# A change to a kernel

A Trainium2 kernel in raw Bass. Each change is traced through the code before it is run; then its result is given, and at the end why.

## The inputs

The reference program's inputs, by name, type and shape:

~~~text
x: float32 [4, 1024, 512]
cond_1024: float32 [4, 512]
itok_BxS_2_50255: int32 [4, 1024]
L0_cond_Wq1: float32 [512, 512]
L0_cond_bq1: float32 [512]
L0_cond_Wq2: float32 [512, 512]
L0_cond_bq2: float32 [512]
L0_cond_Wk1: float32 [512, 512]
L0_cond_bk1: float32 [512]
L0_cond_Wk2: float32 [512, 512]
L0_cond_bk2: float32 [512]
L0_cond_Wv: float32 [1024, 512]
L0_cond_bv: float32 [512]
L0_cond_alpha: float32 []
L1_cond_time_maa_k: float32 [512]
L1_cond_time_maa_r: float32 [512]
L1_cond_w_recept: float32 [512, 512]
L1_cond_w_key: float32 [16, 512, 1024]
L1_cond_w_value: float32 [16, 1024, 512]
~~~

## The kernel

This version passes the check below. Parts that the changes do not touch are left out, as marked.

~~~python
from contextlib import ExitStack
import concourse.bass as bass
from concourse import mybir
F32 = mybir.dt.float32
F32R = mybir.dt.float32r
I32 = mybir.dt.int32
U32 = mybir.dt.uint32
ACT = mybir.ActivationFunctionType
ALU = mybir.AluOpType
AX = mybir.AxisListType
P = 128
HASH_PRIME = 5099
MIN_CAPACITY = 4
def build(nc, A):
    B, S, D = A["x"].shape
    E, _, F = A["w_key"].shape
    N = B * S
    CAP = max(MIN_CAPACITY, N // E)
    DC = D // P
    J = S // P
    JH = J // 2
    SH = S // 2
    FC = F // P
    CT = CAP // P
    NT = B * J
    SCALE = 1.0 / float(D) ** 0.5
    RAW = 4
    UNITS = 8
    KU = UNITS // 2
    RES = 4
    assert (D, J, FC, CT, E) == (512, 8, 8, 2, 16)
    xk_dram = nc.dram_tensor("xk_slots", (2 * N, D), F32, kind="Internal").ap()
    y_dram = nc.dram_tensor("y_slots", (N + 1, D), F32, kind="Internal").ap()
    shift_dram = nc.dram_tensor("shifted", (B, P + 1, D), F32, kind="Internal").ap()
    crow_dram = nc.dram_tensor("cond_rows", (B, D), F32, kind="Internal").ap()
# ... lines 36 to 39 left out
    with ExitStack() as ctx:
        def sem(name):
            return ctx.enter_context(nc.semaphore(name))
        def alloc(stack):
            return lambda name, shape, dt: stack.enter_context(nc.sbuf_tensor(name, shape, dt))
# ... lines 45 to 116 left out
        with ExitStack() as room:
# ... lines 118 to 121 left out
            with ExitStack() as inner:
                sbf = alloc(inner)
                xrT_hi = sbf("xrT_hi", [P, 2, D], F32R)
                xrT_lo = sbf("xrT_lo", [P, 2, D], F32R)
            with ExitStack() as inner:
                wr_raw = alloc(inner)("wr_raw", [P, DC, D], F32)
            xe_hi = sbm("xe_hi", [P, DC, CAP], F32R)
# ... lines 129 to 131 left out
            xrow = sbm("xrow", [P, CT, D], F32)
            with ExitStack() as inner:
                xr = alloc(inner)("xr", [P, 2, D], F32)
            relu = sbm("relu", [P, 2, CAP], F32)
            hsq = sbm("hsq", [P, 2, CAP], F32)
# ... lines 137 to 139 left out
            gate_early = sbm("gate_early", [P, 3, D], F32)
        with ExitStack() as room:
            sbf = alloc(room)
            y_got = sbf("y_got", [P, J, D], F32)
            res = sbf("res", [P, RES, D], F32)
            gate = sbf("gate", [P, J, D], F32)
        ps = ctx.enter_context(nc.psum_tensor("ps", [P, 8, 512], F32))
# ... lines 147 to 149 left out
        def tr_bank(n):
            return ps[:, 2 + n % 3, :]
        def out_bank(n):
            return ps[:, 6 + n % 2, :]
        ld_wq, ld_wk, ld_x, ld_wv2, ld_wv1 = (sem(n) for n in ("ld_wq", "ld_wk", "ld_x", "ld_wv2", "ld_wv1"))
        ld_tok, ld_small, ld_x1, ld_brow, ld_wr, ld_before = (
            sem(n) for n in ("ld_tok", "ld_small", "ld_x1", "ld_brow", "ld_wr", "ld_before"))
        ld_raw = [sem(f"ld_raw{i}") for i in range(RAW)]
        ld_xrow = sem("ld_xrow")
        consts_ok, own_ok, tot_ok, earlier_done, index_ok = (
            sem(n) for n in ("consts_ok", "own_ok", "tot_ok", "earlier_done", "index_ok"))
        misc_done, misc_ok = sem("misc_done"), sem("misc_ok")
        mean_ok, wv_hi_ok, wv_lo_ok, crow_ok, crow_stored = (
            sem(n) for n in ("mean_ok", "wv_hi_ok", "wv_lo_ok", "crow_ok", "crow_stored"))
        zeroed, zero_row, cond_rows = sem("zeroed"), sem("zero_row"), sem("cond_rows")
        tr_done, tr_hi, tr_lo = sem("tr_done"), sem("tr_hi"), sem("tr_lo")
        out_done, out_hi, out_free = sem("out_done"), sem("out_hi"), sem("out_free")
        s_done, max_done, exp_done = sem("s_done"), sem("max_done"), sem("exp_done")
        row_done, row_ok, x1_ok = sem("row_done"), sem("row_ok"), sem("x1_ok")
        shift_out, shift_in = sem("shift_out"), sem("shift_in")
        scattered = [sem(f"scattered{i}") for i in range(2)]
        t_done, t_hi, t_lo = sem("t_done"), sem("t_hi"), sem("t_lo")
        v_used, w_hi, w_lo = sem("v_used"), sem("w_hi"), sem("w_lo")
        h_done, relu_ok, h_hi_ok, h_lo_ok = sem("h_done"), sem("relu_ok"), sem("h_hi_ok"), sem("h_lo_ok")
        y_done, y_copied = sem("y_done"), sem("y_copied")
        y_stored = [sem(f"y_stored{i}") for i in range(CT)]
        xr_ok, g_t_done, g_t_hi, g_t_lo = sem("xr_ok"), sem("g_t_done"), sem("g_t_hi"), sem("g_t_lo")
        g_done, gate_ok, res_ok = sem("g_done"), sem("gate_ok"), sem("res_ok")
        y_here = [sem(f"y_here{i}") for i in range(J)]
        stored = [sem(f"stored{i}") for i in range(RES)]
        settled = sem("settled")
        dve_chain, pool_chain = sem("dve_chain"), sem("pool_chain")
        inv_ok, xr_sub, xr_mul = sem("inv_ok"), sem("xr_sub"), sem("xr_mul")
        vsum_step, xk_step, idx_copied, hsq_ok, scaled, scaled_even = (
            sem(n) for n in ("vsum_step", "xk_step", "idx_copied", "hsq_ok", "scaled", "scaled_even"))
        TR0, OUT0, HI0 = 8, 6, 4
        def TR(b, k):
            return TR0 + (8 + 2 * J) * b + k
        def OUT(b, k):
            return OUT0 + 24 * b + k
        def PV(b, i):
            return OUT(b, 12 + i if i < 3 else 16 + i)
        def HI(b, k):
            return HI0 + 16 * b + k
        def W(e, u):
            return UNITS * e + u
        def MT(e, g):
            return DC + 2 * e + g
        def half(p):
            return 1 - p
        def query(i):
            return (i + JH) % J
        EARLY = 3
        def gate_tile(b, k):
            return k if not isinstance(b, int) or b else (1, 2, 3, 0, 4, 5, 6, 7)[k]
        def gate_at(b, k):
            return gate_early[:, k, :] if isinstance(b, int) and b == 0 and k < EARLY else gate[:, k, :]
        def tile(b, j):
            return x1[:, bass.ds((b * J + j) * D, D)]
        def batch_of(view, b):
            return view[b] if isinstance(b, int) else view[bass.ds(b, 1)].rearrange("a p n -> (a p) n")
        block = ctx.enter_context(nc.Block())
        @block.sync
        def _(sp):
            x_in_flat = x_in[:].rearrange("p j d -> p (j d)")
            sp.dma_start(wq_raw[:], A["Wq2"].rearrange("(c p) e -> p c e", p=P)).then_inc(ld_wq, 16)
            sp.dma_start(wk_raw[:], A["Wk2"].rearrange("(c p) e -> p c e", p=P)).then_inc(ld_wk, 16)
            sp.dma_start(x_in_flat, x_v[0][:, half(0) * JH * D:(half(0) + 1) * JH * D]).then_inc(ld_x, 16)
            sp.dma_start(wv1_raw[:], A["Wv"][0:D, :].rearrange("(c p) e -> p c e", p=P)).then_inc(ld_wv1, 16)
            def load_half(b, p, after):
                h = half(p)
                sp.wait_ge(tr_done, after + 1)
                sp.dma_start(x_in_flat, batch_of(x_v, b)[:, h * JH * D:(h + 1) * JH * D]).then_inc(ld_x, 16)
            def load_residual(b):
                sp.dma_start(x1[:, bass.ds(b * J * D, J * D)], batch_of(x_v, b)).then_inc(ld_x1, 16)
            def load_row(b):
                sp.dma_start(b_row[:], crow_dram[bass.ds(b, 1), :].partition_broadcast(P)).then_inc(ld_brow, 16)
            load_half(0, 1, TR(0, 3))
            sp.dma_start(wv2_raw[:], A["Wv"][D:2 * D, :].rearrange("(c p) e -> p c e", p=P)).then_inc(ld_wv2, 16)
            sp.wait_ge(crow_ok, 1)
# ... lines 230 to 236 left out
            sp.dma_start(xk_dram[0:N, :].rearrange("(p r) d -> p r d", p=P),
                         dx[:].unsqueeze(1).broadcast_to((P, N // P, D))).then_inc(zeroed, 16)
            def batch_loads(b, last):
                load_half(b, 1, TR(b, 3))
                if not last:
                    load_half(b + 1, 0, TR(b, 7))
                sp.wait_ge(ld_x1, 16 * b)
                load_residual(b)
                sp.wait_ge(x1_ok, J * b)
                load_row(b)
            with sp.Fori(1, B - 1) as b:
                batch_loads(b, False)
            batch_loads(B - 1, True)
            def load_unit(e, u):
                if u < KU:
                    src = wkey_v[bass.ds(e, 1), :, :, u * CAP:(u + 1) * CAP].rearrange("a p c f -> (a p) c f")
                    dst = w_raw[:, u % RAW, :].rearrange("p (c f) -> p c f", c=DC)
                else:
                    v = 2 * (u - KU)
                    src = wval_v[bass.ds(e, 1), :, v:v + 2, :].rearrange("a p k d -> (a p) k d")
                    dst = w_raw[:, u % RAW, :].rearrange("p (k d) -> p k d", k=2)
                sp.dma_start(dst, src).then_inc(ld_raw[u % RAW], 16)
            def load_rows(e):
                sp.dma_start(xrow[:], xk_dram[bass.ds(e * CAP, CAP), :].rearrange("(t p) d -> p t d", p=P)
                             ).then_inc(ld_xrow, 16)
            sp.wait_ge(out_done, OUT(B - 1, 18) + 1)
            for u in range(RAW):
                load_unit(0, u)
            sp.wait_ge(tr_done, TR(B - 1, 23) + 1)
            sp.dma_start(wr_raw[:], A["w_recept"].rearrange("(c p) d -> p c d", p=P)).then_inc(ld_wr, 16)
            for q in scattered:
                sp.wait_ge(q, 16 * NT // 2)
            load_rows(0)
            def load_before(b):
                sp.dma_start(x_before[:], batch_of(shift_dram[:, 0:P, :], b)).then_inc(ld_before, 16)
            load_before(0)
            def expert_loads(e, first, last):
                for u in range(RAW if first else 0, UNITS):
                    sp.wait_ge(w_lo, W(e, u) - RAW + 1)
                    load_unit(e, u)
                if not last:
                    sp.wait_ge(t_done, MT(e, 1) + 1)
                    load_rows(e + 1)
            expert_loads(0, True, False)
            with sp.Fori(1, E - 1) as e:
                expert_loads(e, False, False)
            expert_loads(E - 1, False, True)
            def batch_results(b, last):
                for k in range(J):
                    j = gate_tile(b, k)
                    sp.wait_ge(res_ok, b * J + k + 1)
                    sp.dma_start(batch_of(out_v, b)[:, j * D:(j + 1) * D], res[:, k % RES, :]
                                 ).then_inc(stored[k % RES], 16)
                    if j == 0 and not last:
                        load_before(b + 1)
            batch_results(0, False)
            with sp.Fori(1, B - 1) as b:
                batch_results(b, False)
            batch_results(B - 1, True)
            for q in stored:
                sp.wait_ge(q, 16 * NT // RES)
        @block.scalar
        def _(act):
            def hi(out, in_, done, bias=0.0, scale=1.0, func=ACT.Copy):
                nc.scalar.activation(out, in_, func, bias=bias, scale=scale).then_inc(done, 1)
            def tr_split(n, out):
                act.wait_ge(tr_done, n + 1)
                hi(out, tr_bank(n), tr_hi)
            act.dma_start(tok[:].rearrange("p (b j) -> p b j", b=B),
                          A["tok"].rearrange("b (p j) -> p b j", p=P)).then_inc(ld_tok, 16)
            for dst, src in ((bq4[:], A["bq2"].rearrange("(c p) -> c p", p=P)),
                             (cond4[:], A["cond"]),
                             (bv4[:], A["bv"].rearrange("(a d) -> a d", a=1).partition_broadcast(B)),
                             (alpha[:], A["alpha"].rearrange("(a d) -> a d", a=1).partition_broadcast(P)),
                             (mk_row[:], A["mk"].rearrange("(a d) -> a d", a=1).partition_broadcast(P)),
                             (mr_row[:], A["mr"].rearrange("(a d) -> a d", a=1).partition_broadcast(P))):
                act.dma_start(dst, src).then_inc(ld_small, 16)
            for k in range(2 * DC):
                tr_split(k, (wqT_hi, wkT_hi)[k // DC][:, k % DC, :])
            def x_split(b, p):
                h = half(p)
                for c in range(DC):
                    act.wait_ge(tr_done, TR(b, DC * p + c) + 1)
                    hi(xT_hi[:, c, h * SH:(h + 1) * SH], tr_bank(TR0 + DC * p + c), tr_hi)
# ... lines 321 to 328 left out
            def z_split(b, k0):
                for c in range(DC):
                    act.wait_ge(out_done, OUT(b, k0 + c) + 1)
                    hi(z_hi[:, c, :], out_bank(OUT0 + k0 + c), out_hi, bias=u_col[:, c, 0:1], func=ACT.Identity)
            def batch(b, first):
                if not first:
                    x_split(b, 0)
                x_split(b, 1)
# ... lines 337 to 343 left out
                for i in range(J):
# ... lines 345 to 347 left out
                    if i == 0:
                        for j in range(J):
                            act.wait_ge(out_done, OUT(b, DC + j) + 1)
                            if j == 0:
                                act.wait_ge(vsum_step, (2 * J - 1) * b)
                                if first:
                                    act.wait_ge(crow_stored, 16)
                            hi(v_hi[:, j, :], out_bank(OUT0 + DC + j), out_hi)
                    for g in range(2):
                        act.wait_ge(tr_done, TR(b, 8 + 2 * i + g) + 1)
                        hi(pT_hi[:, JH * g:JH * (g + 1), :].rearrange("p a n -> p (a n)"),
                           tr_bank(TR0 + 8 + 2 * i + g), tr_hi)
                    if i == JH - 1:
                        z_split(b, 15)
            batch(0, True)
            with act.Fori(1, B) as b:
                batch(b, False)
            def unit_split(e, u, first):
                act.wait_ge(ld_raw[u % RAW], 16 * (2 * e + u // RAW + 1))
                if first:
                    act.wait_ge(tr_done, TR(B - 1, 23) + 1)
                else:
                    if u < KU:
                        act.wait_ge(h_done, FC * (e - 1) + 2 * u + 2)
                    elif u < UNITS - 1:
                        act.wait_ge(v_used, (KU - 1) * (e - 1) + u - KU + 1)
                    else:
                        act.wait_ge(y_done, CT * e)
                hi(wu_hi[:, u, :], w_raw[:, u % RAW, :], w_hi)
            def rows_split(e):
                for g in range(2):
                    act.wait_ge(t_done, MT(e, g) + 1)
                    hi(xe_hi[:, 2 * g:2 * g + 2, :].rearrange("p a n -> p (a n)"), ps[:, g, :], t_hi)
            def copy_y_half(e, t):
                act.wait_ge(y_done, CT * e + t + 1)
                act.wait_ge(y_stored[t], 16 * e)
                nc.scalar.activation(y_out[:, t, :], ps[:, 6 + t, :], ACT.Copy).then_inc(y_copied, 1)
            def copy_y(e):
                for t in range(CT):
                    copy_y_half(e, t)
            def hidden(e, first):
                for f in range(FC):
                    act.wait_ge(h_done, FC * e + f + 1)
                    if not (first and f < 2):
                        act.wait_ge(h_lo_ok, FC * e + f - 1)
                    nc.scalar.activation(relu[:, f % 2, :], ps[:, 2 + f % 4, 0:CAP], ACT.Relu).then_inc(relu_ok, 1)
                    act.wait_ge(relu_ok, FC * e + f + 1)
                    nc.scalar.activation(h_hi[:, f, :], relu[:, f % 2, :], ACT.Square).then_inc(h_hi_ok, 1)
                    if f % 2:
                        unit_split(e, KU + f // 2, first)
            def gate_split(n, k, first):
                act.wait_ge(g_t_done, n + 1)
                if not (first and k < 2):
                    act.wait_ge(g_done, n - 1)
                hi(xrT_hi[:, k % 2, :], ps[:, k % 2, :], g_t_hi)
            def sigmoid(b, k, first):
                n = b * J + k
                act.wait_ge(g_done, n + 1)
                if not first:
                    act.wait_ge(res_ok, n - J + 1)
                nc.scalar.activation(gate_at(b, k), ps[:, 6 + k % 2, :], ACT.Sigmoid).then_inc(gate_ok, 1)
            for u in range(KU):
                unit_split(0, u, True)
            act.wait_ge(vsum_step, (2 * J - 1) * B)
            for g in range(DC):
                act.wait_ge(t_done, g + 1)
                hi(wrT_hi[:, g, :], ps[:, g % 2, :], t_hi)
            gate_split(0, 0, True)
            for k in range(1, EARLY):
                gate_split(k, k, True)
                sigmoid(0, k - 1, True)
            sigmoid(0, EARLY - 1, True)
            rows_split(0)
            hidden(0, True)
            with act.Fori(1, E) as e:
                rows_split(e)
                for u in range(KU):
                    unit_split(e, u, False)
                copy_y(e - 1)
                hidden(e, False)
            copy_y_half(E - 1, 0)
            gate_split(EARLY, EARLY, True)
            copy_y_half(E - 1, 1)
            for k in range(EARLY + 1, J):
                gate_split(k, k, True)
                sigmoid(0, k - 1, True)
            with act.Fori(1, B) as b:
                for k in range(J):
                    gate_split(b * J + k, k, False)
                    if k:
                        sigmoid(b, k - 1, False)
                    else:
                        sigmoid(b - 1, J - 1, False)
            sigmoid(B - 1, J - 1, False)
        @block.vector
        def _(dve):
            chain = [0]
            def link(op):
                chain[0] += 1
                op.then_inc(dve_chain, 1)
                dve.wait_ge(dve_chain, chain[0])
            tt, ts, stt = nc.vector.tensor_tensor, nc.vector.tensor_scalar, nc.vector.scalar_tensor_tensor
            def lo(out, in_, hi_part, done):
                tt(out, in_, hi_part.bitcast(F32), ALU.subtract).then_inc(done, 1)
            for k in range(2 * DC):
                dve.wait_ge(tr_hi, k + 1)
                lo((wqT_lo, wkT_lo)[k // DC][:, k % DC, :], tr_bank(k), (wqT_hi, wkT_hi)[k // DC][:, k % DC, :], tr_lo)
            def x_split(b, p):
                h = half(p)
                for c in range(DC):
                    dve.wait_ge(tr_hi, TR(b, DC * p + c) + 1)
                    lo(xT_lo[:, c, h * SH:(h + 1) * SH], tr_bank(TR0 + DC * p + c),
                       xT_hi[:, c, h * SH:(h + 1) * SH], tr_lo)
            x_split(0, 0)
            dve.wait_ge(misc_ok, 1)
            for k in range(2):
                tt(bq_lo[:, :, k], misc_ps[:, 0:DC], bq_hi[:, :, k].bitcast(F32), ALU.subtract)
            nc.vector.tensor_copy(condT[:].rearrange("p c b -> p (c b)"), misc_ps[:, DC:DC + DC * B]
                                  ).then_inc(misc_ok, 1)
            dve.wait_ge(ld_small, 16 * 6)
            dve.wait_ge(consts_ok, 1)
            link(ts(rest[:], alpha[:], -1.0, 1.0, ALU.mult, ALU.add))
            ts(mean_w[:], mean_w[:], alpha[:], None, ALU.mult).then_inc(mean_ok, 1)
            dve.wait_ge(ld_tok, 16)
            link(ts(e_int[:], tok[:], E - 1, None, ALU.bitwise_and))
            link(ts(tok[:], e_int[:], float(HASH_PRIME % E), None, ALU.mult))
            link(ts(e_int[:], tok[:], E - 1, None, ALU.bitwise_and))
            link(nc.vector.tensor_copy(e_f[:], e_int[:]))
# ... lines 476 to 481 left out
            for b in range(1, B - 1):
                link(tt(earlier[:, b, :], earlier[:, b - 1, :], tot[:, b - 1, :], ALU.add))
            tt(earlier[:, B - 1, :], earlier[:, B - 2, :], tot[:, B - 2, :], ALU.add).then_inc(tot_ok, 1)
            for k in range(DC):
                dve.wait_ge(out_hi, k + 1)
                stt(m_lo[:, k, :], out_bank(k), SCALE, m_hi[:, k, :].bitcast(F32), ALU.mult, ALU.subtract
                    ).then_inc(out_free, 1)
            dve.wait_ge(out_done, 5)
            ts(u_col[:].rearrange("p c k -> p (c k)"), out_bank(4)[:, 0:2 * DC], SCALE, None, ALU.mult
               ).then_inc(out_free, 1)
            dve.wait_ge(out_done, 6)
            tt(crow4[:], out_bank(5)[0:B, :], bv4[:], ALU.add).then_inc(out_free, 1)
            dve.wait_ge(out_free, 6)
            ts(crow4[:], crow4[:], rest[0:B, :], None, ALU.mult).then_inc(crow_ok, 1)
            def token_slots():
                dve.wait_ge(earlier_done, 1)
                link(nc.vector.tensor_copy(rank[:, :, 0, :], row_ps[:, 0:B * E].rearrange("p (b e) -> p b e", b=B)))
                for j in range(1, J):
                    link(tt(rank[:, :, j, :], rank[:, :, j - 1, :], onehot[:, :, j - 1, :], ALU.add))
                rank_f = rank[:].rearrange("p b j e -> p (b j e)")
                link(tt(rank_f, rank_f, onehot[:].rearrange("p b j e -> p (b j e)"), ALU.mult))
# ... lines 503 to 513 left out
            def pv_evacuate(b, i):
                dve.wait_ge(out_done, PV(b, i) + 1)
                dve.wait_ge(ld_x1, 16 * (b + 1))
                dve.wait_ge(inv_ok, b * J + i + 1)
                row = tile(b, query(i))
                stt(row, out_bank(PV(0, i)), row_inv[:, i:i + 1], row, ALU.mult, ALU.add
                    ).then_inc(out_free, 1)
            def z_split(b, k0, h0):
                for c in range(DC):
                    dve.wait_ge(out_hi, HI(b, h0 + c) + 1)
                    stt(z_lo[:, c, :], out_bank(OUT0 + k0 + c), u_col[:, c, 0:1], z_hi[:, c, :].bitcast(F32),
                        ALU.add, ALU.subtract).then_inc(out_free, 1)
            def batch(b, first):
# ... lines 527 to 535 left out
                for i in range(J):
# ... lines 537 to 545 left out
                    if i == 3:
                        dve.wait_ge(row_done, b + 1)
                        dve.wait_ge(ld_brow, 16 * (b + 1))
                        tt(b_row[:], row_ps, b_row[:], ALU.add).then_inc(row_ok, 1)
                    dve.wait_ge(exp_done, b * J + i + 1)
                    nc.vector.reciprocal(row_inv[:, i:i + 1], row_sum[:, i:i + 1]).then_inc(inv_ok, 1)
                    for g in range(2):
                        dve.wait_ge(tr_hi, TR(b, 8 + 2 * i + g) + 1)
                        lo(pT_lo[:, JH * g:JH * (g + 1), :].rearrange("p a n -> p (a n)"),
                           tr_bank(TR0 + 8 + 2 * i + g),
                           pT_hi[:, JH * g:JH * (g + 1), :].rearrange("p a n -> p (a n)"), tr_lo)
                    if first and i == 0:
                        token_slots()
                    if i == JH - 1:
                        z_split(b, 15, 12)
            batch(0, True)
            with dve.Fori(1, B) as b:
                batch(b, False)
            def unit_split(e, u):
                dve.wait_ge(w_hi, W(e, u) + 1)
                lo(wu_lo[:, u, :], w_raw[:, u % RAW, :], wu_hi[:, u, :], w_lo)
            def rows_split(e):
                for g in range(2):
                    dve.wait_ge(t_hi, MT(e, g) + 1)
                    lo(xe_lo[:, 2 * g:2 * g + 2, :].rearrange("p a n -> p (a n)"), ps[:, g, :],
                       xe_hi[:, 2 * g:2 * g + 2, :].rearrange("p a n -> p (a n)"), t_lo)
            def shifted_rows(b, k, rows):
                n, j = b * J + k, gate_tile(b, k)
                if j == 0:
                    dve.wait_ge(ld_before, 16 * (b + 1))
                before = x_before[:] if j == 0 else tile(b, j - 1)
                row = rows[:, k % 2, :]
                tt(row, before, tile(b, j), ALU.subtract).then_inc(xr_sub, 1)
                dve.wait_ge(xr_sub, n + 1)
                tt(row, row, mr_row[:], ALU.mult).then_inc(xr_mul, 1)
                dve.wait_ge(xr_mul, n + 1)
                tt(row, row, tile(b, j), ALU.add).then_inc(xr_ok, 1)
            def gate_split(n, k):
                dve.wait_ge(g_t_hi, n + 1)
                lo(xrT_lo[:, k % 2, :], ps[:, k % 2, :], xrT_hi[:, k % 2, :], g_t_lo)
            dve.wait_ge(tr_done, TR(B - 1, 23) + 1)
            dve.wait_ge(x1_ok, J)
            shifted_rows(0, 0, xr_early)
            shifted_rows(0, 1, xr_early)
            pv_evacuate(B - 1, J - 1)
            for g in range(DC):
                dve.wait_ge(t_hi, g + 1)
                lo(wrT_lo[:, g, :], ps[:, g % 2, :], wrT_hi[:, g, :], t_lo)
            for k in range(EARLY):
                gate_split(k, k)
                if k + 2 < EARLY:
                    dve.wait_ge(g_t_done, k + 1)
                    shifted_rows(0, k + 2, xr_early)
            for u in range(KU):
                unit_split(0, u)
            rows_split(0)
            for u in range(KU, UNITS):
                unit_split(0, u)
            with dve.Fori(1, E) as e:
                rows_split(e)
                for u in range(UNITS):
                    unit_split(e, u)
            def scale_y(b, k):
                j = gate_tile(b, k)
                dve.wait_ge(gate_ok, b * J + k + 1)
                dve.wait_ge(y_here[j], 16 * (b + 1))
                tt(y_got[:, j, :], y_got[:, j, :], gate_at(b, k), ALU.mult).then_inc(scaled_even, 1)
            LAG = 5
            dve.wait_ge(h_lo_ok, FC * E)
            dve.wait_ge(x1_ok, NT)
            for k in range(EARLY, J):
                if k >= EARLY + 2:
                    dve.wait_ge(g_t_done, k - 1)
                shifted_rows(0, k, xr)
                if k > EARLY:
                    gate_split(k - 1, k - 1)
            for k in range(0, J - LAG, 2):
                scale_y(0, k)
            with dve.Fori(1, B) as b:
                for k in range(J):
                    dve.wait_ge(g_t_done, b * J + k - 1)
                    shifted_rows(b, k, xr)
                    gate_split(b * J + k - 1, (k - 1) % 2)
                    if (k - LAG) % 2 == 0:
                        if k >= LAG:
                            scale_y(b, k - LAG)
                        else:
                            scale_y(b - 1, k - LAG + J)
            gate_split(NT - 1, 1)
            for k in range(J - LAG, J):
                if k % 2 == 0:
                    scale_y(B - 1, k)
        @block.gpsimd
        def _(pool):
            chain = [0]
            def link(op):
                chain[0] += 1
                op.then_inc(pool_chain, 1)
                pool.wait_ge(pool_chain, chain[0])
            def settle():
                pool.sem_inc(settled, 1)
            tt = nc.gpsimd.tensor_tensor
            link(nc.gpsimd.memset(ident[:], 0.0))
            link(nc.gpsimd.affine_select(out=ident[:], in_=ident[:], compare_op=ALU.not_equal, fill=1.0, base=0,
                                         pattern=[[-1, P]], channel_multiplier=1))
            link(nc.gpsimd.memset(upper[:], 1.0))
            link(nc.gpsimd.affine_select(out=upper[:], in_=upper[:], compare_op=ALU.is_gt, fill=0.0, base=0,
                                         pattern=[[1, P]], channel_multiplier=-1))
            link(nc.gpsimd.memset(ones[:], 1.0))
            link(nc.gpsimd.memset(dx[:], 0.0))
            nc.gpsimd.memset(mean_w[:], -1.0 / S).then_inc(consts_ok, 1)
            nc.gpsimd.iota(own_i[:].rearrange("p (b j) -> p b j", b=B), [[S, B], [1, J]], base=N,
                           channel_multiplier=J).then_inc(own_ok, 1)
            pool.dma_start(shift_dram[:, 0, :], A["cond"]).then_inc(cond_rows, 16)
            pool.dma_start(y_dram[N:N + 1, :], dx[0:1, :]).then_inc(zero_row, 16)
            pool.wait_ge(zeroed, 16)
            pool.wait_ge(zero_row, 16)
            pool.wait_ge(cond_rows, 16)
            def x1_tile(b, i):
                pool.wait_ge(out_free, PV(b, i) + 1)
                pool.wait_ge(row_ok, b + 1)
                settle()
                row = tile(b, query(i))
                tt(row, row, b_row[:], ALU.add).then_inc(x1_ok, 1)
                pool.wait_ge(x1_ok, b * J + i + 1)
            def xk_tile(b, k, j, before):
                step = 3 * (b * J + k)
                settle()
                tt(dx[:], before, tile(b, j), ALU.subtract).then_inc(xk_step, 1)
                pool.wait_ge(xk_step, step + 1)
                tt(dx[:], dx[:], mk_row[:], ALU.mult).then_inc(xk_step, 1)
                pool.wait_ge(xk_step, step + 2)
                pool.wait_ge(scattered[k % 2], 16 * (b * (J // 2) + k // 2))
                settle()
                tt(xk[:, k % 2, :], dx[:], tile(b, j), ALU.add).then_inc(xk_step, 1)
                pool.wait_ge(xk_step, step + 3)
                settle()
                pool.indirect_dma_start(
                    out=xk_dram, out_offset=bass.IndirectOffsetOnAxis(ap=idx_now[:, j:j + 1].bitcast(U32), axis=0),
                    in_=xk[:, k % 2, :], in_offset=None).then_inc(scattered[k % 2], 16)
            def batch(b, first):
# ... lines 687 to 690 left out
                settle()
                nc.gpsimd.tensor_copy(idx_now[:], scat_idx[:, bass.ds(b * J, J)]).then_inc(idx_copied, 1)
                steps = 2 * J - 1
                if not first:
                    pool.wait_ge(row_done, b)
                pool.wait_ge(out_free, OUT(b, DC) + 1)
                tt(dx[:], v_hi[:, 0, :].bitcast(F32), v_lo[:, 0, :].bitcast(F32), ALU.add).then_inc(vsum_step, 1)
                for k in range(1, steps):
                    j = (k + 1) // 2
                    if k % 2:
                        pool.wait_ge(out_free, OUT(b, DC + j) + 1)
                    pool.wait_ge(vsum_step, steps * b + k)
                    tt(dx[:], dx[:], (v_hi, v_lo)[(k + 1) % 2][:, j, :].bitcast(F32), ALU.add).then_inc(vsum_step, 1)
                pool.wait_ge(idx_copied, b + 1)
                for i in range(J):
                    j = query(i)
# ... lines 707 to 710 left out
                    if i:
                        if j == 0:
                            pool.wait_ge(shift_in, 16 * (b + 1))
                        xk_tile(b, i - 1, j, tile(b, j - 1) if j else x_before[:])
                    if j == J - 1:
                        pool.wait_ge(shift_out, 16 * (b + 1))
                        settle()
                        pool.dma_start(x_before[:], batch_of(shift_dram[:, 0:P, :], b)).then_inc(shift_in, 16)
                xk_tile(b, J - 1, query(0), tile(b, query(J - 1)))
            batch(0, True)
            with pool.Fori(1, B) as b:
                batch(b, False)
            def hidden(e, first):
                for f in range(FC):
                    n = FC * e + f
                    pool.wait_ge(relu_ok, n + 1)
                    tt(hsq[:, f % 2, :], relu[:, f % 2, :], relu[:, f % 2, :], ALU.mult).then_inc(hsq_ok, 1)
                    pool.wait_ge(hsq_ok, n + 1)
                    pool.wait_ge(h_hi_ok, n + 1)
                    tt(h_lo[:, f, :], hsq[:, f % 2, :], h_hi[:, f, :].bitcast(F32), ALU.subtract
                       ).then_inc(h_lo_ok, 1)
            def store_y(e):
                for t in range(CT):
                    pool.wait_ge(y_copied, CT * e + t + 1)
                    settle()
                    pool.dma_start(y_dram[bass.ds(e * CAP + t * P, P), :], y_out[:, t, :]).then_inc(y_stored[t], 16)
            hidden(0, True)
            with pool.Fori(1, E) as e:
                store_y(e - 1)
                hidden(e, False)
            store_y(E - 1)
            def indices(b):
                settle()
                nc.gpsimd.tensor_copy(idx_now[:], gath_idx[:, bass.ds(b * J, J)]).then_inc(idx_copied, 1)
                pool.wait_ge(idx_copied, B + b + 1)
                settle()
            def gather(j):
                pool.indirect_dma_start(
                    out=y_got[:, j, :], out_offset=None, in_=y_dram,
                    in_offset=bass.IndirectOffsetOnAxis(ap=idx_now[:, j:j + 1].bitcast(U32), axis=0)
                ).then_inc(y_here[j], 16)
            for q in scattered:
                pool.wait_ge(q, 16 * NT // 2)
            for q in y_stored:
                pool.wait_ge(q, 16 * E)
            indices(0)
            for k in range(J):
                gather(gate_tile(0, k))
            def batch_results(b, first, last):
                for k in range(J):
                    n, j = b * J + k, gate_tile(b, k)
                    pool.wait_ge(y_here[j], 16 * (b + 1))
                    if k % 2 == 0:
                        pool.wait_ge(scaled_even, b * (J // 2) + k // 2 + 1)
                    else:
                        pool.wait_ge(gate_ok, n + 1)
                        tt(y_got[:, j, :], y_got[:, j, :], gate_at(b, k), ALU.mult).then_inc(scaled, 1)
                        pool.wait_ge(scaled, b * (J // 2) + k // 2 + 1)
                    if not (first and k < RES):
                        pool.wait_ge(stored[k % RES], 16 * (b * (J // RES) + k // RES))
                    settle()
                    tt(res[:, k % RES, :], y_got[:, j, :], tile(b, j), ALU.add).then_inc(res_ok, 1)
                    if not last:
                        settle()
                        nc.gpsimd.tensor_copy(idx_now[:, j:j + 1], gath_idx[:, bass.ds((b + 1) * J + j, 1)]
                                              ).then_inc(idx_copied, 1)
                        pool.wait_ge(idx_copied, B + 1 + n + 1)
                        pool.wait_ge(res_ok, n + 1)
                        settle()
                        gather(j)
            batch_results(0, True, False)
            with pool.Fori(1, B - 1) as b:
                batch_results(b, False, False)
            batch_results(B - 1, False, True)
        @block.tensor
        def _(pe):
            def mm3(out, l_hi, l_lo, r_hi, r_lo, start, stop):
                nc.tensor.matmul(out, l_hi, r_hi, start=start, stop=False)
                nc.tensor.matmul(out, l_hi, r_lo, start=False, stop=False)
                return nc.tensor.matmul(out, l_lo, r_hi, start=False, stop=stop)
            pe.wait_ge(consts_ok, 1)
            for k in range(2 * DC):
# ... lines 793 to 801 left out
            def transpose_x(b, p):
                pe.wait_ge(ld_x, 16 * (2 * b + p + 1))
                for c in range(DC):
                    pe.wait_ge(tr_lo, TR(b, DC * p + c) - 2)
                    for t in range(JH):
                        op = nc.tensor.transpose(tr_bank(TR0 + DC * p + c)[:, t * P:(t + 1) * P],
                                                 x_in[:, t, c * P:(c + 1) * P], ident[:])
                    op.then_inc(tr_done, 1)
# ... lines 810 to 825 left out
            counts = row_ps[:, 0:B * E]
            nc.tensor.matmul(counts, upper[:], tot[:].rearrange("p b e -> p (b e)"), start=True, stop=False)
            nc.tensor.matmul(counts, ones[:], earlier[:].rearrange("p b e -> p (b e)"), start=False, stop=True
                             ).then_inc(earlier_done, 1)
# ... lines 830 to 842 left out
            def z_tiles(b, p):
                k0, h = 15 if p else 0, half(p)
                pe.wait_ge(tr_lo, TR(b, DC * (p + 1) - 1) + 1)
                for t in range(DC):
                    pe.wait_ge(out_free, OUT(b, k0 + t) - 1)
                    for c in range(DC):
                        op = mm3(out_bank(OUT0 + k0 + t), m_hi[:, c, t * P:(t + 1) * P], m_lo[:, c, t * P:(t + 1) * P],
                                 xT_hi[:, c, h * SH:(h + 1) * SH], xT_lo[:, c, h * SH:(h + 1) * SH],
                                 c == 0, c == DC - 1)
                    op.then_inc(out_done, 1)
            def v_tiles(b):
                for j in range(J):
                    pe.wait_ge(out_free, OUT(b, DC + j) - 1)
                    for c in range(DC):
                        op = mm3(out_bank(OUT0 + DC + j), xT_hi[:, c, j * P:(j + 1) * P], xT_lo[:, c, j * P:(j + 1) * P],
                                 wv_hi[:, c, :], wv_lo[:, c, :], c == 0, c == DC - 1)
                    op.then_inc(out_done, 1)
            def scores(b, i):
                q = (i % JH) * P
                for k in range(2):
                    for c in range(DC):
                        if i % JH == 0 and k == 0:
                            pe.wait_ge(out_free, OUT(b, (15 if i else 0) + c) + 1)
                        if i == 0 and k == 0 and c == 0:
                            pe.wait_ge(tr_lo, TR(b, 2 * DC - 1) + 1)
                        op = mm3(ps[:, k, :], z_hi[:, c, q:q + P], z_lo[:, c, q:q + P],
                                 xT_hi[:, c, k * SH:(k + 1) * SH], xT_lo[:, c, k * SH:(k + 1) * SH],
                                 c == 0, c == DC - 1)
                op.then_inc(s_done, 1)
            def transpose_p(b, i):
                pe.wait_ge(exp_done, b * J + i + 1)
                for g in range(2):
                    pe.wait_ge(tr_lo, TR(b, 8 + 2 * i + g) - 2)
                    for t in range(JH):
                        k = JH * g + t
                        op = nc.tensor.transpose(tr_bank(TR0 + 8 + 2 * i + g)[:, t * P:(t + 1) * P],
                                                 prob[:, k * P:(k + 1) * P], ident[:])
                    op.then_inc(tr_done, 1)
            def values(b, i):
                pe.wait_ge(out_free, PV(b, i) - 1)
                for j in range(J):
                    if j % JH == 0:
                        pe.wait_ge(tr_lo, TR(b, 8 + 2 * i + j // JH) + 1)
                    if i == 0 and j == 0:
                        pe.wait_ge(out_free, OUT(b, 2 * DC + JH - 1) + 1)
                    op = mm3(out_bank(PV(0, i)), pT_hi[:, j, :], pT_lo[:, j, :], v_hi[:, j, :], v_lo[:, j, :],
                             j == 0, j == J - 1)
                op.then_inc(out_done, 1)
            def mean_row(b):
                pe.wait_ge(vsum_step, (2 * J - 1) * (b + 1))
                pe.wait_ge(mean_ok, 1)
                nc.tensor.matmul(row_ps, mean_w[:], dx[:], start=True, stop=True).then_inc(row_done, 1)
            def batch(b, first):
                if not first:
# ... lines 897 to 925 left out
            def transpose_xr(n, k, rows, first):
                pe.wait_ge(xr_ok, n + 1)
                if not (first and k < 2):
                    pe.wait_ge(g_t_lo, n - 1)
                for c in range(DC):
                    op = nc.tensor.transpose(ps[:, k % 2, c * P:(c + 1) * P], rows[:, k % 2, c * P:(c + 1) * P],
                                             ident[:])
                op.then_inc(g_t_done, 1)
            def gate_product(n, k, first):
                pe.wait_ge(g_t_lo, n + 1)
                if not (first and k < 2):
                    pe.wait_ge(gate_ok, n - 1)
                for c in range(DC):
                    op = mm3(ps[:, 6 + k % 2, :], xrT_hi[:, k % 2, c * P:(c + 1) * P], xrT_lo[:, k % 2, c * P:(c + 1) * P],
                             wrT_hi[:, c, :], wrT_lo[:, c, :], c == 0, c == DC - 1)
                op.then_inc(g_done, 1)
# ... lines 942 to 948 left out
            def transpose_rows(e):
                pe.wait_ge(ld_xrow, 16 * (e + 1))
                for g in range(2):
                    pe.wait_ge(t_lo, MT(e, g) - 1)
                    for c in range(2):
                        for t in range(CT):
                            op = nc.tensor.transpose(ps[:, g, c * CAP + t * P:c * CAP + (t + 1) * P],
                                                     xrow[:, t, (2 * g + c) * P:(2 * g + c + 1) * P], ident[:])
                    op.then_inc(t_done, 1)
# ... lines 958 to 984 left out
            def expert_out(e):
                for t in range(CT):
                    expert_out_half(e, t)
            pe.wait_ge(g_t_lo, EARLY)
            transpose_rows(0)
            hidden(0, True)
            pe.wait_ge(gate_ok, EARLY)
            with pe.Fori(1, E) as e:
                transpose_rows(e)
# ... lines 994 to 1005 left out
_INS = {"x": "x", "cond": "cond_1024", "tok": "itok_BxS_2_50255", "Wq2": "L0_cond_Wq2", "bq2": "L0_cond_bq2",
# ... lines 1007 to 1009 left out
def kernel(**inputs):
# ... lines 1011 to 1016 left out
    for short, name in _INS.items():
        a = _np.ascontiguousarray(inputs[name])
        arrays[f"in_{name}"] = a
        args[short] = nc.dram_tensor(f"in_{name}", a.shape, _mybir.dt.from_np(a.dtype), kind="ExternalInput").ap()
    args["out"] = nc.dram_tensor("out_0", inputs["x"].shape, _mybir.dt.float32, kind="ExternalOutput").ap()
# ... lines 1022 to 1025 left out
~~~

## The check

Each version is built for the chip and then run in the instruction-level simulator with its race detector on. The run must end, and the outputs must be finite and agree with the reference within bounds. A version can fail by a data race, a semaphore race, a deadlock, NaN or inf, wrong values, a read of memory that it has not written, or a refusal by the build. The simulator fills memory that was never written with NaN and refuses most reads of bytes that still belong to an earlier tile.

## Change 1, to the kernel above

~~~diff
--- before.py
+++ after.py
@@ -180,8 +180,8 @@
         settled = sem("settled")
         dve_chain, pool_chain = sem("dve_chain"), sem("pool_chain")
         inv_ok, xr_sub, xr_mul = sem("inv_ok"), sem("xr_sub"), sem("xr_mul")
-        vsum_step, xk_step, idx_copied, hsq_ok, scaled, scaled_even = (
-            sem(n) for n in ("vsum_step", "xk_step", "idx_copied", "hsq_ok", "scaled", "scaled_even"))
+        vsum_step, xk_step, idx_copied, hsq_ok, scaled, scaled_pool = (
+            sem(n) for n in ("vsum_step", "xk_step", "idx_copied", "hsq_ok", "scaled", "scaled_pool"))
         TR0, OUT0, HI0 = 8, 6, 4
         def TR(b, k):
             return TR0 + (8 + 2 * J) * b + k
@@ -199,9 +199,15 @@
             return 1 - p
         def query(i):
             return (i + JH) % J
+        POOL_SCALES = (3, 7)
         EARLY = 3
         def gate_tile(b, k):
             return k if not isinstance(b, int) or b else (1, 2, 3, 0, 4, 5, 6, 7)[k]
+        def pool_scales(k):
+            return k in POOL_SCALES
+        def scaled_at(b, k):
+            mine = [i for i in range(J) if pool_scales(i) == pool_scales(k)]
+            return len(mine) * b + mine.index(k) + 1
         def gate_at(b, k):
             return gate_early[:, k, :] if isinstance(b, int) and b == 0 and k < EARLY else gate[:, k, :]
         def tile(b, j):
@@ -281,18 +287,22 @@
             with sp.Fori(1, E - 1) as e:
                 expert_loads(e, False, False)
             expert_loads(E - 1, False, True)
-            def batch_results(b, last):
+            def batch_results(b, ahead):
                 for k in range(J):
                     j = gate_tile(b, k)
                     sp.wait_ge(res_ok, b * J + k + 1)
                     sp.dma_start(batch_of(out_v, b)[:, j * D:(j + 1) * D], res[:, k % RES, :]
                                  ).then_inc(stored[k % RES], 16)
-                    if j == 0 and not last:
-                        load_before(b + 1)
-            batch_results(0, False)
-            with sp.Fori(1, B - 1) as b:
+                    if k == JH and ahead:
+                        sp.wait_ge(xr_ok, (b + 1) * J + 1)
+                        load_before(b + 2)
+            sp.wait_ge(xr_ok, EARLY + 1)
+            load_before(1)
+            batch_results(0, True)
+            with sp.Fori(1, B - 2) as b:
+                batch_results(b, True)
+            for b in range(B - 2, B):
                 batch_results(b, False)
-            batch_results(B - 1, True)
             for q in stored:
                 sp.wait_ge(q, 16 * NT // RES)
         @block.scalar
@@ -404,7 +414,7 @@
                 n = b * J + k
                 act.wait_ge(g_done, n + 1)
                 if not first:
-                    act.wait_ge(res_ok, n - J + 1)
+                    act.wait_ge(scaled_pool if pool_scales(k) else scaled, scaled_at(b - 1, k))
                 nc.scalar.activation(gate_at(b, k), ps[:, 6 + k % 2, :], ACT.Sigmoid).then_inc(gate_ok, 1)
             for u in range(KU):
                 unit_split(0, u, True)
@@ -431,13 +441,16 @@
             for k in range(EARLY + 1, J):
                 gate_split(k, k, True)
                 sigmoid(0, k - 1, True)
-            with act.Fori(1, B) as b:
+            def gates(b, first):
                 for k in range(J):
                     gate_split(b * J + k, k, False)
                     if k:
                         sigmoid(b, k - 1, False)
                     else:
-                        sigmoid(b - 1, J - 1, False)
+                        sigmoid(b - 1, J - 1, first)
+            gates(1, True)
+            with act.Fori(2, B) as b:
+                gates(b, False)
             sigmoid(B - 1, J - 1, False)
         @block.vector
         def _(dve):
@@ -609,8 +622,7 @@
                 j = gate_tile(b, k)
                 dve.wait_ge(gate_ok, b * J + k + 1)
                 dve.wait_ge(y_here[j], 16 * (b + 1))
-                tt(y_got[:, j, :], y_got[:, j, :], gate_at(b, k), ALU.mult).then_inc(scaled_even, 1)
-            LAG = 5
+                tt(y_got[:, j, :], y_got[:, j, :], gate_at(b, k), ALU.mult).then_inc(scaled, 1)
             dve.wait_ge(h_lo_ok, FC * E)
             dve.wait_ge(x1_ok, NT)
             for k in range(EARLY, J):
@@ -619,22 +631,24 @@
                 shifted_rows(0, k, xr)
                 if k > EARLY:
                     gate_split(k - 1, k - 1)
-            for k in range(0, J - LAG, 2):
-                scale_y(0, k)
-            with dve.Fori(1, B) as b:
+            def gate_rows(b, k):
+                dve.wait_ge(g_t_done, b * J + k - 1)
+                shifted_rows(b, k, xr)
+                gate_split(b * J + k - 1, (k - 1) % 2)
+            with dve.Fori(1, B - 1) as b:
                 for k in range(J):
-                    dve.wait_ge(g_t_done, b * J + k - 1)
-                    shifted_rows(b, k, xr)
-                    gate_split(b * J + k - 1, (k - 1) % 2)
-                    if (k - LAG) % 2 == 0:
-                        if k >= LAG:
-                            scale_y(b, k - LAG)
-                        else:
-                            scale_y(b - 1, k - LAG + J)
+                    gate_rows(b, k)
+                    if not pool_scales(k):
+                        scale_y(b - 1, k)
+            todo = [(b, k) for b in (B - 2, B - 1) for k in range(J) if not pool_scales(k)]
+            for k in range(J):
+                gate_rows(B - 1, k)
+                for _ in range(2):
+                    if todo[0] <= (B - 1, k - 2):
+                        scale_y(*todo.pop(0))
             gate_split(NT - 1, 1)
-            for k in range(J - LAG, J):
-                if k % 2 == 0:
-                    scale_y(B - 1, k)
+            for b, k in todo:
+                scale_y(b, k)
         @block.gpsimd
         def _(pool):
             chain = [0]
@@ -760,12 +774,12 @@
                 for k in range(J):
                     n, j = b * J + k, gate_tile(b, k)
                     pool.wait_ge(y_here[j], 16 * (b + 1))
-                    if k % 2 == 0:
-                        pool.wait_ge(scaled_even, b * (J // 2) + k // 2 + 1)
+                    if pool_scales(k):
+                        pool.wait_ge(gate_ok, n + 1)
+                        tt(y_got[:, j, :], y_got[:, j, :], gate_at(b, k), ALU.mult).then_inc(scaled_pool, 1)
+                        pool.wait_ge(scaled_pool, scaled_at(b, k))
                     else:
-                        pool.wait_ge(gate_ok, n + 1)
-                        tt(y_got[:, j, :], y_got[:, j, :], gate_at(b, k), ALU.mult).then_inc(scaled, 1)
-                        pool.wait_ge(scaled, b * (J // 2) + k // 2 + 1)
+                        pool.wait_ge(scaled, scaled_at(b, k))
                     if not (first and k < RES):
                         pool.wait_ge(stored[k % RES], 16 * (b * (J // RES) + k // RES))
                     settle()
~~~

### Trace

1. Hunks in order, no judgement.
 - Names: semaphore `scaled_even` goes, `scaled_pool` comes.
 - Helpers: `POOL_SCALES = (3, 7)`, `pool_scales`, `scaled_at`.
 - SP: `load_before(b + 1)` no longer hangs on `j == 0`. `load_before(1)` is issued on `xr_ok` and later ones at `k == JH`; touches `x_before`, `ld_before`.
 - ACT `sigmoid`: the wait on `res_ok` becomes one on `scaled` or `scaled_pool`; touches `gate`.
 - ACT loop: batch 1 is peeled as `gates(1, True)`.
 - DVE `scale_y`: increments `scaled`; `LAG` goes.
 - DVE loop: `scale_y(0, k)` outside the loop goes. `scale_y(b - 1, k)` runs for every k outside (3, 7) inside `Fori(1, B - 1)`; the last two batches go through `todo`. Touches `y_got`, `gate`, `gate_early`.
 - Pool: multiplies only k = 3 and 7 itself; otherwise waits on `scaled`.

2. Counts. `scaled_at(b, k)` has `mine` = [3, 7] for Pool and [0, 1, 2, 4, 5, 6] for DVE. Batch 0: `scaled_pool` 1 and 2; `scaled` 1 to 6. Batch 1: 3, 4 and 7 to 12. Each semaphore has one incrementing engine, in increasing (b, k). The numbers agree.

3. SP: can `ld_before` be met by the wrong load? `load_before(1)` waits `xr_ok` >= 4, that is n = 3, where `gate_tile(0, 3)` = 0. That row's first subtraction reads `x_before`, and it finished through `xr_sub` and `xr_mul` before `xr_ok` 4. `load_before(2)` waits `xr_ok` >= 9, produced after DVE passed `ld_before` >= 32. So one load at a time is outstanding between waits, and the old contents have been read.

4. SP progress. With N // E = 256 and S = 1024, B is 4. In batch 0 at k = 4, SP waits for `xr_ok` 9. DVE makes this in `gate_rows(1, 0)`, needing `g_t_done` >= 7 and `ld_before` >= 32, whose load was issued before `batch_results(0, True)`. No cycle through SP appears. Trips: b = 0 loads 2, the Fori trip b = 1 loads 3, and b = 2, 3 load none.

5. ACT `sigmoid`. `sigmoid(0, 7, True)` in `gates(1, True)` needs no prior reader, since it is the first write of `gate[:, 7, :]`. `sigmoid(1, 3, False)` waits `scaled_pool` >= 1, raised by Pool's multiply of (0, 3), the last reader of that slot. `sigmoid(1, 0, False)` waits `scaled` >= 1, raised by the first DVE `scale_y`. The new waits cover the readers of the gate slot, as the result add reads only `y_got` and `x1`.

6. DVE tail. `todo` holds 12 pairs. k = 0, 1, 2 pop batch B - 2 entirely. k = 3 pops (B-1, 0) and (B-1, 1), as (B-1, 1) <= (B-1, 1). k = 4 pops (B-1, 2); k = 5 none, because 4 > 3; k = 6 pops 4; k = 7 pops 5; the remainder is [6]. The list is never empty when `todo[0]` is read. For (B-1, 1), `sigmoid` comes after ACT's split of k = 2, whose rows DVE has already produced. The PE loop that issues the transposes is among the left-out lines, so the tensor side of this order is not confirmed.

7. DVE Fori, first trip, b = 1 at run time. The call is `scale_y(b - 1, k)` with k = 0. Question: which tile and gate does it address for batch 0? `gate_tile` uses `k if not isinstance(b, int) or b else (1, 2, 3, 0, 4, 5, 6, 7)[k]`, and `gate_at` picks `gate_early` only if `isinstance(b, int) and b == 0`. The loop variable is not a Python int: `batch_of` distinguishes the same case and uses `bass.ds(b, 1)`. Inside the Fori, `b - 1` is therefore an expression, although its value is 0. So `j` = 0 and the gate operand is `gate[:, 0, :]`.

8. Who wrote `gate[:, 0, :]` by then? Batch 0's sigmoids for k = 0, 1, 2 are called with integer 0 and EARLY = 3, so they write `gate_early`. The first writer of `gate[:, 0, :]` is `sigmoid(1, 0, False)`, and that waits `scaled` >= 1, which this very DVE multiply raises. So no schedule writes the slot before the read.

9. Do the DVE waits hold it off? `gate_ok` >= 0*8 + 0 + 1 = 1 was met by the early sigmoid long before. `y_here[0]` >= 16 is met by Pool's gather of tile 0. `gate_rows(1, 0)` before it depends on transposes and splits, all of which step 5 and step 4 let proceed. The multiply thus executes, on bytes of a buffer allocated in the last `room`. They hold either nothing or leftovers of a tile in the earlier room, never a value under the name `gate`.

10. Was the earlier code open to this? There the Fori called `scale_y(b - 1, k - LAG + J)` only for k < 5, giving k = 4 and 6 under the parity test. Neither is permuted nor early. k = 0 and 2 of batch 0 went through `scale_y(0, k)` with integer 0. The removed lines carried that care; the new loop has k = 0, 1, 2 as well.

11. Further consequence. Pool's `batch_results(0, True, False)` has integer 0, so for k = 0 it reads `y_got[:, 1, :]` after `scaled` >= 1. DVE scaled tile 0 instead, so tile 1 is not multiplied. DVE then writes `y_got[:, 1, :]` at its k = 1, with only `y_here[1]` >= 16 before it, while Pool reads tile 1 and gathers into it again. Nothing orders those two, so a data race follows too, but one DVE step later than the read of step 7. The final values would also be wrong.

12. Weighing. Semaphore counts, SP loads, and the tail close. The certain fault is DVE's first `scale_y` in the Fori reading `gate[:, 0, :]`, unwritten on every schedule since its first writer waits for that read. The race on `y_got[:, 1, :]` comes after it, and NaN would be a consequence of the same read. The forecast is a refused read of memory that was never written or still holds an earlier tile's data.

Verdict before the run: it reads memory that it has not written, or goes out of bounds (chance of passing: 3 in 100).

### Result

The version read memory that it had not written, or went out of bounds.

~~~text
RuntimeError: Attempt to read data for sbuf tensor gate (id: 90) accessed memory that's potentially conflicting with
  - wu_hi (line 44, 
~~~

## Trying a fix

Steps 7 and 8 found it: the refused read of `gate`, whose bytes still conflict with `wu_hi` (the list is cut there), is the first Fori trip's `scale_y(b - 1, k)`. Batch 0 needs integer 0, so trip 1 must be peeled; step 11's mismatch goes too.

~~~diff
--- before.py
+++ after.py
@@ -636,9 +636,12 @@
                 shifted_rows(b, k, xr)
                 gate_split(b * J + k - 1, (k - 1) % 2)
-            with dve.Fori(1, B - 1) as b:
+            def rows_and_scales(b):
                 for k in range(J):
                     gate_rows(b, k)
                     if not pool_scales(k):
                         scale_y(b - 1, k)
+            rows_and_scales(1)
+            with dve.Fori(2, B - 1) as b:
+                rows_and_scales(b)
             todo = [(b, k) for b in (B - 2, B - 1) for k in range(J) if not pool_scales(k)]
             for k in range(J):
~~~

With integer 1, `scale_y(0, k)` takes tiles 1, 2, 3 and `gate_early` for k = 0, 1, 2, matching Pool's order. Since B is 4, `Fori(2, B - 1)` runs once, for batch 1; `todo` keeps batches 2 and 3, so every `scaled` count stays. The peeled instructions keep their order and waits. The remaining risk is a deadlock or race in the new schedule that the refused read hid, as the PE loop is left out; the printed waits close. Chance of passing: 88 in 100.

The patched version passed the check.

The run confirms that the peeled first trip ends both the refused read and the wrong tile choice, and that the schedule behind it closes in the simulator; the patched version was not run on a chip. The patch cures the fault and keeps the change's split of the scaling. "The peeled instructions keep their order and waits" is not exact: for k = 0, 1, 2 of batch 0 the wait on `y_here[j]` follows the tile and moves from `y_here[0]`, `y_here[1]`, `y_here[2]` to `y_here[1]`, `y_here[2]`, `y_here[3]`. "trip 1 must be peeled" is too strong: a Python `range(1, B - 1)` would also supply integer 0.

## Why change 1 failed

The rule is in the code: `gate_tile` and `gate_at` recognise batch 0 only through `isinstance(b, int)`, and inside a `Fori` `b - 1` can be an expression even where its value is 0, as it is here. The passing kernel ran k = 0 and 2 of batch 0 as `scale_y(0, k)` with an integer and left the odd k to Pool, which also used integer 0. A chip would be harmed too (not run): by the code, stale bytes would scale the wrong tile.

The trace in hindsight. The forecast was right. Steps 7 and 8 decided it: an integer test on a loop expression, then a first writer that waits on the reader. Step 11 is false in "with only `y_here[1]` >= 16 before it": the multiply also waits `gate_ok` >= 2, and `gate_rows(1, 1)` precedes it. Neither holds it behind Pool's read of tile 1 on the printed lines, so its race remains likely, not run; the patched version lacks it, since DVE there scales tile 1 at k = 0. The result settles step 9's doubt: the slot still overlapped an earlier tile. Step 6 leaves the PE loop open because its lines are left out; the patched version passed with the same tail.

To carry over. When work for a specially treated first batch moves into a run-time loop, check that each helper's `isinstance(b, int)` test still sees an integer 0, and which buffer and tile it picks if not.
